# A change to a kernel

A Trainium2 kernel in raw Bass. Each change is traced through the code before it is run; then its result is given, and at the end why.

## The inputs

From the reference program:

~~~python
kernel_name = 'mk_xattn_ffn_d1_seqx_r4_9c85bd'
~~~

The reference program's inputs, by name, type and shape:

~~~text
x: float32 [8, 512, 256]
ctx_1024: float32 [8, 512, 256]
L0_xattn_Wq: float32 [256, 256]
L0_xattn_Wkv: float32 [256, 512]
L0_xattn_Wo: float32 [256, 256]
L0_xattn_rel_bias: float32 [32, 16]
L0_ffn_gate_weight: float32 [32, 256]
L0_ffn_e_score_correction_bias: float32 [32]
L0_ffn_experts_gate_up: float32 [32, 256, 256]
L0_ffn_experts_down: float32 [32, 256, 128]
L0_ffn_shared_gate_w: float32 [256, 256]
L0_ffn_shared_up_w: float32 [256, 256]
L0_ffn_shared_down_w: float32 [256, 256]
~~~

## The kernel

This version passes the check below. Parts that the changes do not touch are left out, as marked.

~~~python
import numpy as np
import concourse.bass as bass
import concourse.mybir as mybir
from contextlib import ExitStack
F32 = mybir.dt.float32
BF16 = mybir.dt.bfloat16
I32 = mybir.dt.int32
U32 = mybir.dt.uint32
ALU = mybir.AluOpType
ACT = mybir.ActivationFunctionType
X = mybir.AxisListType.X
P = 128
B, S, E = 8, 512, 256
H, D = 16, 16
TB = S // P
EC = E // P
# ... lines 17 to 32 left out
TABLES = HP * NEAR_W + 3 * HB * NEAR_W // 2
# ... lines 34 to 42 left out
NE, TOPK, NG, TOPG, SCALE = 32, 6, 8, 4, 2.5
GS = NE // NG
FI, SI = 128, 256
REG = B * S + P
PADS = NE * REG
ROWW = E + 2 * NE
TILES = 224
# ... lines 50 to 52 left out
    def __init__(self, sem, per=1, ahead=2):
        self.sem, self.per, self.ahead = sem, per, ahead
    def value(self, n, part=None):
        return (n + self.ahead) * self.per + (self.per if part is None else part)
def stand_alone(eng, passed):
    eng.sem_inc(passed, 1)
def build(nc, a, out):
    ctx = ExitStack()
    counts = []
    def sem(name):
        return ctx.enter_context(nc.semaphore(name))
    def count(name, per=1, ahead=2):
# ... lines 65 to 67 left out
    def dram(name, shape, dt):
        return nc.dram_tensor(name, shape, dt, kind="Internal").ap()
    with ctx:
        sc = dict(
            parts=dram("parts", [B, 2, E, 3, S], BF16),
            v=dram("v", [B, P, H // 4, TB, 4 * D], F32),
            diag=dram("diag", [H, P, DIAG + P], F32),
            krows=dram("krows", [KS - ROW_MAX, S], BF16),
            far=dram("far", [3, TB, H, S], BF16),
            negmax=dram("negmax", [B, 3, NS, P], BF16),
            x1=dram("x1", [B, P, TB, E], F32),
            slots=dram("slots", [PADS + P, ROWW], F32),
            tiletab=dram("tiletab", [3, P, 2], I32),
            y=dram("y", [NY, E], F32),
        )
        passed = sem("passed")
        c1, c2 = project_counts(count, sem), attend_counts(count, sem)
        c3, c4, c5 = route_counts(count, sem), expert_counts(count, sem), combine_counts(count, sem)
        with ExitStack() as held:
            ident = held.enter_context(nc.sbuf_tensor("ident", [P, P], F32))
            identb = held.enter_context(nc.sbuf_tensor("identb", [P, P], BF16))
            tiles = held.enter_context(nc.sbuf_tensor("tiles", [1, 3, 2 * P], I32))
            ready = held.enter_context(nc.sbuf_tensor("ready", [P, YR], I32))
            weights = held.enter_context(nc.sbuf_tensor("weights", [P, NE * WE], F32))
            near = weights[:, 0:HP * NEAR_W].rearrange("p (h w) -> p h w", h=HP)
            nearb = weights[:, HP * NEAR_W:TABLES].bitcast(BF16).rearrange("p (t h w) -> p t h w", t=3, h=HB)
            qs, ks = (weights[:, TABLES + i * H * S:TABLES + (i + 1) * H * S].bitcast(BF16)
                      .rearrange("p (u h s) -> p u h s", u=2, h=H) for i in range(2))
            spare = weights[:, TABLES + 2 * H * S:NE * WE]
            project(nc, a, sc, counts, sem, c1, c2, passed, ident, identb, near, weights[:, 0:2 * TB * S], qs, ks)
            with nc.sbuf_tensor("acc", [P, B, TB, E], F32) as acc:
                attend(nc, a, sc, c2, c3, passed, ident, identb, near, nearb, qs, ks, tiles, weights, c4["weights"], spare, acc, ready)
                experts(nc, a, sc, c4, c5, passed, ident, tiles, weights, acc, ready)
                combine(nc, a, sc, c5, passed, ident, acc, weights, out)
class Tables:
    def __init__(self, es, nc, a, sc, sem, ident, identb, banks, small, diagonals, rest, parts):
        def sb(name, shape, dt=F32):
            return es.enter_context(nc.sbuf_tensor("tb_" + name, shape, dt))
        self.a, self.sc, self.ident, self.identb = a, sc, ident, identb
        self.loaded, self.dve, self.pe, self.act, self.out = (sem("tb_" + n) for n in ("loaded", "dve", "pe", "act", "out"))
# ... lines 108 to 114 left out
    def load(self, sp):
        for dst, src in ((self.ident, "eye"), (self.rel, "rel_bias"), (self.oh_diag, "onehot_diag"), (self.oh_far, "onehot_far"),
                         (self.krows32, "krows")):
            sp.dma_start(dst[:, :], self.a[src]).then_inc(self.loaded, 16)
    def store(self, sp):
        sc = self.sc
        sp.wait_ge(self.act, 1)
        skewed = bass.AP(tensor=sc["diag"].tensor, offset=0, ap=[[P * (DIAG + P), H], [DIAG + P + 1, P], [1, DIAG]])
        sp.dma_start(skewed, self.ediag[:, :].rearrange("h (o i) -> h o i", o=1).to_broadcast([H, P, DIAG])).then_inc(self.out, 16)
# ... lines 124 to 128 left out
    def less_max(self, v):
        dve = self.dve
        v.wait_ge(self.loaded, 80)
        v.tensor_copy(self.identb[:, :], self.ident[:, :]).then_inc(dve, 1)
        v.reduce_max(self.relmax[:, :], self.rel[:, :], X).then_inc(dve, 1)
        v.wait_ge(dve, 2)
        v.tensor_scalar(self.frest[:, 0, 0:BUCKETS], self.rel[:, :], self.relmax[:, 0:1], None, ALU.subtract).then_inc(dve, 1)
# ... lines 136 to 157 left out
    def products(self, t):
        t.wait_ge(self.dve, 3)
        t.transpose(self.pt, self.frest[:, 0, 0:BUCKETS], self.ident[0:H, 0:H]).then_inc(self.pe, 1)
# ... lines 161 to 167 left out
def project_counts(count, sem):
    return dict(
        weights=sem("pr_weights"), near_in=sem("pr_near_in"), half=sem("pr_half"),
# ... lines 171 to 177 left out
def project(nc, a, sc, counts, sem, c, c2, passed, ident, identb, near, scratch, qs, ks):
    def pair(name, shape, dt=F32):
        return [es.enter_context(nc.sbuf_tensor(f"pr_{name}{u}", shape, dt)) for u in range(2)]
    with ExitStack() as es:
        wq = es.enter_context(nc.sbuf_tensor("wq", [P, EC, E], F32))
        wkv = es.enter_context(nc.sbuf_tensor("wkv", [P, EC, 2 * E], F32))
        half = es.enter_context(nc.sbuf_tensor("half", [P, TB], F32))
# ... lines 185 to 190 left out
        tables = Tables(es, nc, a, sc, sem, ident, identb, qk, tp[1], tp[0], scratch, ks[:, 1, :, :])
# ... lines 192 to 196 left out
        def _(sp):
            def load_x(n, u):
                sp.dma_start(x[u][:, :, :], x_rows[bass.ds(n, 1)].rearrange("o p t e -> (o p) t e")).then_inc(c["x_in"][u].sem, 16)
            def load_c(n, u):
                sp.dma_start(cT[u][:, :, :], cT_cols[bass.ds(n, 1)].rearrange("o p c s -> (o p) c s")).then_inc(c["c_in"][u].sem, 16)
            def step(n, u, last):
                if not last:
                    sp.wait_ge(c["xn"].sem, c["xn"].value(n))
                    load_x(n + 2, u)
                sp.wait_ge(c["part3"].sem, c["part3"].value(n))
                sp.dma_start(parts_d[bass.ds(n, 1)].rearrange("o p w s -> (o p) w s"),
                             parts[u][:, :, :, :].rearrange("p w t s -> p w (t s)")).then_inc(c["parts_out"][u].sem, 16)
                sp.wait_ge(c["v"].sem, c["v"].value(n))
                sp.dma_start(sc["v"][bass.ds(n, 1)].rearrange("o p g k w -> (o p) g k w"), vt[u][:, :, :, :]).then_inc(c["v_out"][u].sem, 16)
                if not last:
                    load_c(n + 2, u)
# ... lines 213 to 217 left out
            sp.dma_start(wq[:, :, :], a["wq"].rearrange("(c p) e -> p c e", p=P)).then_inc(c["weights"], 16)
            sp.dma_start(wkv[:, :, :], a["wkv"].rearrange("(c p) e -> p c e", p=P)).then_inc(c["weights"], 16)
# ... lines 220 to 227 left out
            for at_, h, width in runs(POOL_PAIRS):
                sp.dma_start(near[:, at_:at_ + width, :], sc["diag"][h:h + width, :, P - 1:P - 1 + NEAR_W].rearrange("h k j -> k h j")).then_inc(c["near_in"], 16)
# ... lines 230 to 233 left out
            for u in range(2):
                sp.dma_start(ks[ROW_MAX:KS, u, :, :], sc["krows"].rearrange("r (o s) -> r o s", o=1).to_broadcast([KS - ROW_MAX, H, S])).then_inc(c2["rows"], 16)
                sp.dma_start(qs[ROW_FAR:KS, u, :, :], sc["far"].rearrange("p k h s -> (p k) h s")).then_inc(c2["rows"], 16)
# ... lines 237 to 241 left out
        def _(g):
            g.memset(half[:, :], -0.5).then_inc(c["half"], 1)
            g.wait_ge(c["half"], 1)
            def body(n, u):
                g.wait_ge(c["stats"].sem, c["stats"].value(n))
                stand_alone(g, passed)
                g.tensor_scalar(var[u][:, :], mv[u][:, :, 1], EPS, None, ALU.add).then_inc(c["rstd"].sem, 1)
# ... lines 249 to 254 left out
        def _(v):
# ... lines 256 to 265 left out
            def normalise(n, u):
                v.wait_ge(c["rstd"].sem, c["rstd"].value(n))
                v.wait_ge(c["tp"].sem, c["tp"].value(n - 2))
                for t in range(TB):
                    v.tensor_scalar(xn[u][:, t, :], x[u][:, t, :], mv[u][:, t, 0:1], rstd[u][:, t:t + 1],
                                    ALU.subtract, ALU.mult).then_inc(c["xn"].sem, 1)
# ... lines 272 to 327 left out
        def _(t_):
# ... lines 329 to 362 left out
            t_.wait_ge(c["weights"], 32)
# ... lines 364 to 368 left out
def attend_counts(count, sem):
    return dict(
        once=sem("at_once"), rows=sem("at_rows"), raw_in=sem("at_raw_in"), near=sem("at_near"), near_rest=sem("at_near_rest"),
# ... lines 372 to 401 left out
def load_stacks(sp, sc, qs, ks, loaded, n, odd, half):
    heads = slice(H // 2 * half, H // 2 * (half + 1))
    for i, (qi, ki) in enumerate(TERMS):
        for k, dst, part in ((0, qs, qi), (1, ks, ki)):
            src = sc["parts"][bass.ds(n, 1), k, heads.start * D:heads.stop * D, part, :].rearrange("o (h d) s -> (o d) h s", d=D)
# ... lines 407 to 410 left out
def route_counts(count, sem):
    return dict(
        once=sem("rt_once"), init=sem("rt_init"), end=sem("rt_end"), pads=sem("rt_pads"), padrow=sem("rt_padrow"),
        tab=sem("rt_tab"), tiles=sem("rt_tiles"), dummy=sem("rt_dummy"), base_out=count("rt_base_out", 16),
# ... lines 415 to 417 left out
        cnt=count("rt_cnt"), up=count("rt_up", 2), silu=count("rt_silu", 2), h=count("rt_h", 4),
        dn=count("rt_dn", 2), base=count("rt_base", 2),
    )
R_SELECTED = 23
# ... lines 422 to 428 stand in the diff
            return es.enter_context(nc.sbuf_tensor("at_" + name, shape, dt))
        def rt(name, shape, dt=F32):
            return es.enter_context(nc.sbuf_tensor("rt_" + name, shape, dt))
        def pair(name, shape, dt=F32):
            return [rt(f"{name}{u}", shape, dt) for u in range(2)]
        def ps(name, shape, dt=F32):
            return es.enter_context(nc.psum_tensor("at_" + name, shape, dt))
        wo = sb("wo", [P, EC, E])
        vt = sb("vt", [P, TB, H, VW])
        vc = spare[:, 0:TB * E].rearrange("p (g k w) -> p g k w", g=H // 4, k=TB)
# ... lines 439 to 442 left out
        on = spare[:, TB * E:2 * TB * E].rearrange("p (t e) -> p t e", e=E)
        onT = sb("onT", [P, EC, S])
        x1 = [sb(f"x1_{u}", [P, TB, E]) for u in range(2)]
        nm, nmT = sb("nm", [P, NS]), sb("nmT", [NH2, 2, 3, P], BF16)
        gate, wsh, wsd = rt("gate", [P, EC, NE]), rt("wsh", [P, EC, 2 * SI]), rt("wsd", [P, SI // P, E])
        ebias, regions = rt("ebias", [P, NE]), rt("regions", [P, NE])
        before, ones = rt("before", [P, P], BF16), rt("ones", [P, P], BF16)
        before32, half = rt("before32", [P, P]), rt("half", [P, TB])
        rows, slots = pair("rows", [P, TB, ROWW]), pair("slots", [P, TB, TOPK], U32)
        pairs = [b[:, :, E:ROWW].rearrange("p t (e c) -> p t e c", c=2) for b in rows]
        rows_i = [b[:, :, :, 1].bitcast(I32) for b in pairs]
        xT = [acc[:, n, :, :].rearrange("p t (c q) -> p c t q", c=EC) for n in range(B)]
        nmean = rt("nmean", [P, TB])
        st, mv, var, rstd = rt("st", [P, TB, 6]), rt("mv", [P, TB, 2]), rt("var", [P, TB]), rt("rstd", [P, TB])
        ex, sig, sfc = rt("ex", [P, TB, NE]), rt("sig", [P, TB, NE]), rt("sfc", [P, TB, NE])
        gmax, gtop, gleft = rt("gmax", [P, TB, NG]), rt("gtop", [P, TB, 8]), rt("gleft", [P, TB, NG])
        cand, left, top = rt("cand", [P, TB, NE + 8]), rt("left", [P, TB, NE + 8]), rt("top", [P, TB, 8])
        selb, wgt = rt("selb", [P, TB + 1, NE], BF16), rt("wgt", [P, TB, NE + 1])
        wsum, winv = rt("wsum", [P, TB]), rt("winv", [P, TB])
        carry, key, ktop = rt("carry", [P, NE]), rt("key", [P, TB, NE]), rt("ktop", [P, TB, 8])
# ... lines 463 to 469 stand in the diff
        num, start, tab_i = rt("num", [P, 2]), rt("start", [P, 2]), rt("tab_i", [P, 3, 2], I32)
        sp_ = [ps(f"s{i}", [P, S]) for i in range(3)]
        st_ = [ps(f"st{i}", [P, S]) for i in range(3)]
        op = ps("o", [P, S])
        mp = ps("m", [P, TB, P])
        flat_m = mp[:, :, :].rearrange("p a b -> p (a b)")
        m_lg, m_cnt = flat_m[:, 0:TB * NE].rearrange("p (t e) -> p t e", e=NE), flat_m[:, 0:(TB + 1) * NE].rearrange("p (t e) -> p t e", e=NE)
        m_sel = flat_m[:, 2 * P:3 * P]
        up, down = [(st_[0], st_[1]), (st_[2], sp_[0])], [b[:, :].rearrange("p (t e) -> p t e", e=E) for b in sp_[1:3]]
        block = es.enter_context(nc.Block())
        x_rows = a["x"].rearrange("(b t p) e -> b p t e", b=B, t=TB)
        pieces = [("up", 0, 0), ("up", 0, 1)]
# ... lines 482 to 492 stand in the diff
                sp.wait_ge(c["nmT"].sem, c["nmT"].value(n, 4 * (i + 1)))
                sp.dma_start(sc["negmax"][n:n + 1, :, NH2 * i:NH2 * (i + 1)].rearrange("o t c q -> (o c) t q"),
                             nmT[:, i, :, :]).then_inc(c["nm_out"][i].sem, 16)
                sp.wait_ge(c["nm_out"][i].sem, c["nm_out"][i].value(n))
                sp.dma_start(qs[ROW_MAX:ROW_FAR, n % 2, H // 2 * i:H // 2 * (i + 1), :].rearrange("t h s -> t (h s)"),
# ... lines 498 to 511 left out
            load_stacks(sp, sc, qs, ks, c["stack"], 0, 0, 1)
            maxima(0, 0)
            load_stacks(sp, sc, qs, ks, c["stack"], 1, 1, 0)
            for dst_, src in ((gate, a["gateT"].rearrange("(c p) e -> p c e", p=P)), (wsh, a["shared"]), (wsd, a["shared_dn"]),
                              (ebias, a["ebias"].to_broadcast([P, NE])),
                              (regions, a["regions"]), (before32, a["before"])):
                sp.dma_start(dst_[tuple(slice(None) for _ in dst_.shape)], src).then_inc(r["once"], 16)
            for n in range(B):
# ... lines 520 to 522 left out
                maxima(n, 1)
                if n + 1 < B:
                    sp.wait_ge(c["st"].sem, c["st"].value(n - 1))
                    load_stacks(sp, sc, qs, ks, c["stack"], n + 1, (n + 1) % 2, 1)
# ... lines 527 to 532 stand in the diff
                if n + 1 < B:
                    maxima(n + 1, 0)
            sp.wait_ge(c["st"].sem, c["st"].value(B - 1))
            sp.wait_ge(c["mul"].sem, c["mul"].value(B - 1))
            for i in range(B):
                part = slice(i * (NE // B * WE), (i + 1) * (NE // B * WE))
                if i == B - 2:
# ... lines 540 to 553 stand in the diff
            sp.wait_ge(r["pads"], 16 * NE)
        @block.vector
        def _(v):
            def row_max(n, j):
                v.wait_ge(c["s"].sem, c["s"].value(n, j + 1))
                if j % NH2 == 0:
                    v.wait_ge(c["nmp"].sem, c["nmp"].value(n - 1, j // NH2 + 1))
                v.reduce_max(nm[:, j:j + 1], sp_[j % 3][:, :], X, negate=True).then_inc(c["mx"].sem, 1)
# ... lines 562 to 572 left out
            def divide(n, g):
                v.wait_ge(c["op"].sem, c["op"].value(n, g + 1))
                heads = mp[:, :, :].rearrange("p t (h w) -> p t h w", w=VW)
                v.wait_ge(c["on"].sem, c["on"].value(n, g))
# ... lines 577 to 579 left out
                v.tensor_tensor(on[:, :, 4 * g * D:4 * (g + 1) * D].rearrange("p t (h d) -> p t h d", d=D), heads[:, :, :, 0:D],
                                rc[:, :, :].rearrange("p t (h o) -> p t h o", o=1).to_broadcast([P, TB, 4, D]), ALU.mult).then_inc(c["on"].sem, 1)
            def add_residual(n, i):
# ... lines 583 to 586 left out
                v.tensor_add(half_, mp[:, :, :].rearrange("p a b -> p (a b)").rearrange("p (t e) -> p t e", e=E), half_).then_inc(c["x1"].sem, 1)
# ... lines 588 to 598 left out
            def gate_hidden(b, i):
# ... lines 600 to 602 left out
                v.scalar_tensor_tensor(h[b % 2][:, i, :], sg[i], 1.0, g[:, :], ALU.add, ALU.mult).then_inc(r["h"].sem, 1)
                v.wait_ge(r["h"].sem, r["h"].value(b, 2 * i + 1))
                v.scalar_tensor_tensor(h[b % 2][:, i, :], h[b % 2][:, i, :], 0.5, u[:, :], ALU.mult, ALU.mult).then_inc(r["h"].sem, 1)
            def choose(b):
                k, u = r["r"], b % 2
                done = [0]
                def step(*ops):
                    if done[0]:
                        v.wait_ge(k.sem, k.value(b, done[0]))
                    if len(ops) == TB:
                        stand_alone(v, passed)
                    for op in ops:
                        op().then_inc(k.sem, 1)
                        done[0] += 1
# ... lines 617 to 659 left out
                step(lambda: v.tensor_tensor(carry[:, :], carry[:, :], m_cnt[:, TB, :], ALU.add),
                     lambda: v.tensor_tensor(key[:, :, :], m_sel.rearrange("p (t e) -> p t e", e=NE), key[:, :, :], ALU.mult))
# ... lines 662 to 665 left out
                step(lambda: v.tensor_scalar(slots[u][:, :, :], ktop[:, :, 0:TOPK], -1.0, None, ALU.add))
                assert done[0] == R_STEPS, done
            def tables():
                end = r["end"]
                done = [0]
                def step(op):
                    if done[0]:
                        v.wait_ge(end, done[0])
                    op().then_inc(end, 1)
                    done[0] += 1
# ... lines 676 to 683 stand in the diff
                step(lambda: v.tensor_tensor_scan(ends[:, :], ntile[:, :], nil[:, :], 0.0, ALU.add, ALU.add))
                step(lambda: v.tensor_tensor(ind[:, :, :], i3(index[:, :]), e3(ends[:, :]), ALU.is_ge))
                step(lambda: v.tensor_reduce(num[:, :], ind[:, :, :], X, ALU.add))
                step(lambda: v.tensor_tensor(ind2[:, :, :], ind[:, :, :], e3(ntile[:, :]), ALU.mult))
                step(lambda: v.tensor_reduce(start[:, :], ind2[:, :, :], X, ALU.add))
                step(lambda: v.tensor_scalar(tab_i[:, 1, :], num[:, :], float(NE - 1), float(WE), ALU.min, ALU.mult))
                step(lambda: v.tensor_scalar(tab_i[:, 2, :], num[:, :], float(NE - 1), 2.0, ALU.min, ALU.mult))
# ... lines 691 to 696 stand in the diff
                step(lambda: v.tensor_scalar(ready[:, :], ready[:, :], 1.0, 16.0, ALU.max, ALU.mult))
                assert done[0] == T_LAST and YR == 8
            choices = {}
            def choosing(b, steps):
                if b not in choices:
# ... lines 702 to 735 left out
            def tail():
                for k in range(len(pieces) + 1):
# ... lines 738 to 752 left out
                        choosing(B - 1, 4)
                        tables()
                    if k >= 1:
                        what, b, i = pieces[k - 1]
                        if what == "up":
                            gate_hidden(b, i)
            for j in range(NH2):
                row_max(0, j)
            for j in range(NH2, NS - 4 * CATCH_UP):
                if j == NH2 + 2:
                    split_max(0, 0)
                row_max(0, j)
# ... lines 765 to 771 stand in the diff
            tail()
        @block.scalar
        def _(s):
            def exp(n, k):
                s.wait_ge(c["pv"].sem, c["pv"].value(n, (k - 4) // 2 + 1))
# ... lines 777 to 802 left out
            def logits_exp(b):
# ... lines 804 to 807 left out
                s.add(ex[:, :, :], ex[:, :, :], 1.0).then_inc(r["ex"].sem, 1)
# ... lines 809 to 812 left out
            def shared_out(b, i):
                s.wait_ge(r["dn"].sem, r["dn"].value(b, i + 1))
                s.copy(acc[:, b, 2 * i:2 * i + 2, :], down[i]).then_inc(r["base"].sem, 1)
# ... lines 816 to 852 left out
            def near_part(p):
                for i in range(len(PE_PAIRS)):
                    if p:
                        s.wait_ge(c["near_rest"], (p - 1) * len(PE_PAIRS) + i + 1)
                    s.copy(nearb[:, p, 2 * i:2 * i + 2, :], raw[i]).then_inc(c["near"], 1)
            s.wait_ge(c["raw_in"], 16 * len(PE_PAIRS))
            near_part(0)
            for h_ in range(0, HP, 2):
                s.activation(near[:, h_:h_ + 2, :], near[:, h_:h_ + 2, :], ACT.Exp).then_inc(c["near"], 1)
# ... lines 862 to 870 left out
        def _(g_):
            def near_bias(n, k):
# ... lines 873 to 875 left out
                g_.wait_ge(c["ex"].sem, c["ex"].value(n, 2 * k + 2))
                g_.tensor_tensor(pr[k % 4][:, :, lo:hi], pr[k % 4][:, :, lo:hi], near[:, h_:h_ + 2, at:at + hi - lo],
                                 ALU.mult).then_inc(c["mul"].sem, 1)
            def norm(b):
                g_.wait_ge(r["stats"].sem, r["stats"].value(b))
                stand_alone(g_, passed)
                g_.tensor_scalar(var[:, :], mv[:, :, 1], EPS, None, ALU.add).then_inc(r["rstd"].sem, 1)
                g_.wait_ge(r["rstd"].sem, r["rstd"].value(b, 1))
                g_.tensor_tensor(rstd[:, :], var[:, :], half[:, :], ALU.pow).then_inc(r["rstd"].sem, 1)
                g_.wait_ge(r["xn"].sem, r["xn"].value(b - 1))
                g_.tensor_scalar(nmean[:, :], mv[:, :, 0], -1.0, None, ALU.mult).then_inc(r["shift"].sem, 1)
                g_.wait_ge(r["rstd"].sem, r["rstd"].value(b))
                g_.wait_ge(r["shift"].sem, r["shift"].value(b, 1))
                g_.tensor_tensor(nmean[:, :], nmean[:, :], rstd[:, :], ALU.mult).then_inc(r["shift"].sem, 1)
            def scatter(b, i):
                t, j = i // TOPK, i % TOPK
                if i == 0:
                    g_.wait_ge(r["r"].sem, r["r"].value(b))
# ... lines 894 to 896 left out
            def near_rest(p):
                for i in range(len(PE_PAIRS)):
                    g_.wait_ge(c["near"], i + 1 + p * (len(PE_PAIRS) + HP // 2))
                    g_.tensor_tensor(raw[i], raw[i], nearb[:, p, 2 * i:2 * i + 2, :], ALU.subtract).then_inc(c["near_rest"], 1)
            init = r["init"]
            g_.memset(vt[:, :, :, D:VW], 0.0).then_inc(c["v_ones"], 1)
            g_.wait_ge(c["v_ones"], 1)
            g_.memset(vt[:, :, :, D:D + 1], 1.0).then_inc(c["v_ones"], 1)
            near_rest(0)
            g_.memset(half[:, :], -0.5).then_inc(init, 1)
            g_.memset(ones[:, :], 1.0).then_inc(init, 1)
            g_.memset(cand[:, :, :], SENT).then_inc(init, 1)
            g_.memset(selb[:, :, :], 0.0).then_inc(init, 1)
            g_.memset(first_row[:, 1:NE], 0.0).then_inc(init, 1)
            g_.memset(nil[:, :], 0.0).then_inc(init, 1)
            g_.memset(padrow[:, :], 0.0).then_inc(init, 1)
            g_.memset(wgt[:, :, NE:NE + 1], 1e-20).then_inc(init, 1)
            g_.iota(first_row[:, 0:1], [[0, 1]], base=-1, channel_multiplier=TB * TOPK, allow_small_or_imprecise_dtypes=True).then_inc(init, 1)
            g_.iota(index[:, :], [[1, 2]], base=0, channel_multiplier=2, allow_small_or_imprecise_dtypes=True).then_inc(init, 1)
            g_.iota(ring[:, :], [[-1, YR]], base=YR - 1, channel_multiplier=0, allow_small_or_imprecise_dtypes=True).then_inc(init, 1)
            g_.wait_ge(init, 11)
            near_rest(1)
            g_.memset(padrow[:, E:ROWW].rearrange("p (e c) -> p e c", c=2)[:, :, 1].bitcast(I32), 1 << 20).then_inc(r["padrow"], 1)
            g_.wait_ge(c["near"], NEAR_DONE)
            for n in range(B):
                for k in range(CH):
                    if ON_POOL[k]:
                        near_bias(n, k)
# ... lines 925 to 938 left out
            for u in range(2):
                g_.wait_ge(r["scat"][u].sem, r["scat"][u].value(B // 2 - 1))
        @block.tensor
        def _(t):
            def scores(n, j):
# ... lines 944 to 949 left out
                t.matmul(sp_[j % 3][:, :], qs[0:KQ, n % 2, h_, qb * P:(qb + 1) * P], ks[0:KQ, n % 2, h_, :], start=True, stop=True).then_inc(c["s"].sem, 1)
# ... lines 951 to 992 left out
                    t.wait_ge(c["on"].sem, c["on"].value(n))
# ... lines 994 to 1009 left out
            def maxima_back(n, i, misc_free):
# ... lines 1011 to 1013 left out
                t.transpose(mp[0:NH2, 0, :], nm[:, NH2 * i:NH2 * (i + 1)], ident[:, :]).then_inc(c["nmp"].sem, 1)
# ... lines 1015 to 1044 left out
            def shared_down(b, i):
                t.wait_ge(r["h"].sem, r["h"].value(b))
                t.wait_ge(r["base"].sem, r["base"].value(b - 1, i + 1))
# ... lines 1048 to 1072 left out
                                    t.wait_ge(c["on"].sem, c["on"].value(n - 1, 3)))
# ... lines 1074 to 1076 left out
                                                      t.wait_ge(c["on"].sem, c["on"].value(n - 1, 3))))
# ... lines 1078 to 1082 left out
                            rows_back(n - 1, RT_XT.index(k), lambda: t.wait_ge(c["on"].sem, c["on"].value(n, 2)))
# ... lines 1084 to 1086 left out
                        count(n - 2, lambda: t.wait_ge(c["on"].sem, c["on"].value(n, 1)))
                    if k == AT_MAX_BACK and not last:
                        maxima_back(n + 1, 0, counted if n >= 2 else lambda: t.wait_ge(c["on"].sem, c["on"].value(n, 1)))
# ... lines 1090 to 1101 left out
                                t.wait_ge(c["on"].sem, c["on"].value(n, g))
# ... lines 1103 to 1111 left out
                        o_back(B - 1, 3, lambda: t.wait_ge(c["on"].sem, c["on"].value(B - 1, 3)))
# ... lines 1113 to 1132 left out
                scores(0, j)
            t.wait_ge(c["once"], 16)
            t.wait_ge(c["rows"], 64)
            t.wait_ge(c["near"], NEAR_DONE)
            maxima_back(0, 0, lambda: None)
            for j in range(NH2, NS - 4 * CATCH_UP):
                scores(0, j)
            t.wait_ge(r["init"], 13)
            for n in range(B):
                batch(n)
            tail()
XR = 16
YR = 8
WE = (EC * 2 * FI) + E
def expert_counts(count, sem):
    def each(name, per=1, ahead=2, ring=2):
        return [count(f"ex_{name}{u}", per, ahead) for u in range(ring)]
    return dict(
        weights=sem("ex_weights"), x1_in=sem("ex_x1_in"), sums=sem("ex_sums"), x_in=each("x_in", 16, ring=XR), y_out=each("y_out", 16, 0, YR),
        tp=each("tp"), xT=each("xT"), up=each("up"), silu=each("silu"), h=each("h"),
        ht=each("ht"), hT=each("hT"), dn=each("dn"), y=each("y"), wi=each("wi"),
    )
def result_rows(sc):
    return sc["y"].rearrange("(n p t j) e -> n p t (j e)", t=TB, j=TOPK, p=P)
def result_buffers(weights):
    return [weights[:, u * TB * TOPK * E:(u + 1) * TB * TOPK * E].rearrange("p (t j e) -> p t j e", t=TB, j=TOPK) for u in range(CR)]
def load_results(sp, sc, c, y, n):
    for k, tiles in zip(c["y_in"][n % CR], (slice(0, TB // 2), slice(TB // 2, TB))):
        sp.dma_start(y[n % CR][:, tiles, :, :].rearrange("p t j e -> p t (j e)"), result_rows(sc)[n, :, tiles]).then_inc(k.sem, 16)
def experts(nc, a, sc, c, c5, passed, ident, tiles, weights, acc, ready):
    with ExitStack() as es:
        def ring(k, name, shape, dt=F32):
            return [es.enter_context(nc.sbuf_tensor(f"ex_{name}{u}", shape, dt)) for u in range(k)]
        def banks(name):
            return [es.enter_context(nc.psum_tensor(f"ex_{name}{u}", [P, 512], F32)) for u in range(2)]
        x, xT = ring(XR, "x", [P, ROWW]), ring(2, "xT", [P, EC, P])
        wi = ring(XR, "wi", [P, 2])
        x1 = es.enter_context(nc.sbuf_tensor("ex_res", [P, B, TB, E], F32))
        sg, h, hT, y = ring(2, "sg", [P, FI]), ring(2, "h", [P, FI]), ring(2, "hT", [FI, P]), ring(YR, "y", [P, E])
        tp, up, hp, dp = banks("tp"), banks("up"), banks("hp"), banks("dp")
        tp_, up_ = [b[:, 0:E].rearrange("p (c q) -> p c q", c=EC) for b in tp], [b[:, 0:2 * FI].rearrange("p (c i) -> p c i", c=2) for b in up]
        block = es.enter_context(nc.Block())
        U = XR
        def step(name, v):
            return c[name][v % len(c[name])]
        def fixed(it):
            return lambda name, v: step(name, v).value((U * it + v) // len(c[name]))
        def loop(eng, body, peel=1):
            for n in range(peel * U):
                body(n % U, n // U, fixed(n // U), n < U, False)
            with eng.Fori(peel, TILES // U - 1) as it:
                held = {}
# ... lines 1185 to 1197 left out
        def _(sp):
            def load(n, u):
                sp.dma_start(x[u][:, :], sc["slots"][bass.ds(entry(sp, 0, n, PADS), P), :]).then_inc(c["x_in"][u].sem, 16)
# ... lines 1201 to 1247 left out
        def _(v):
            def weigh(w, at, used):
                v.wait_ge(step("dn", w).sem, at("dn", w))
                v.wait_ge(step("wi", w).sem, at("wi", w))
                if used:
                    v.wait_ge(step("y_out", w).sem, at("y_out", w - YR))
                v.tensor_scalar(y[w % YR][:, :], dp[w % 2][:, 0:E], wi[w % U][:, 0:1], None, ALU.mult).then_inc(step("y", w).sem, 1)
            def choice(n, u, at, used):
                column = entry(v, 2, n, 2 * (NE - 1))
                v.wait_ge(step("x_in", u).sem, at("x_in", u))
                if used:
                    v.wait_ge(step("y_out", u).sem, at("y_out", u - U))
                v.tensor_copy(wi[u][:, :], x[u][:, bass.ds(column + E, 2)]).then_inc(step("wi", u).sem, 1)
            def body(u, it, at, first, last):
                w = u - 2
                choice(it * U + u, u, at, not first)
                v.wait_ge(step("silu", u).sem, at("silu", u))
                v.tensor_tensor(h[u % 2][:, :], sg[u % 2][:, :], up_[u % 2][:, 1, :], ALU.mult).then_inc(step("h", u).sem, 1)
                if w >= 0 or not first:
                    weigh(w, at, not first or w >= YR)
                if last:
                    part = slice(u % 2 * TB // 2, (u % 2 + 1) * TB // 2)
                    v.wait_ge(c["x1_in"], 16 * B)
                    v.tensor_tensor(acc[:, u // 2, part, :], acc[:, u // 2, part, :], x1[:, u // 2, part, :], ALU.add).then_inc(c["sums"], 1)
# ... lines 1272 to 1275 left out
        def _(t):
            def x_back(v, at):
                t.wait_ge(step("x_in", v).sem, at("x_in", v))
                for i in range(EC):
                    last = t.transpose(tp_[v % 2][:, i, :], x[v % U][:, i * P:(i + 1) * P], ident[:, :])
# ... lines 1281 to 1289 left out
            held = {}
            def h_back(v, at):
                t.wait_ge(step("h", v).sem, at("h", v))
                t.transpose(hp[v % 2][:, 0:P], h[v % 2][:, :], ident[:, :]).then_inc(step("ht", v).sem, 1)
# ... lines 1294 to 1310 left out
            t.wait_ge(c["weights"], 16 * B)
            loop(t, body)
            end = fixed(TILES // U - 1)
# ... lines 1314 to 1319 left out
def combine_counts(count, sem):
    return dict(y_in=[[count(f"co_y_in{u}{i}", 16) for i in range(2)] for u in range(CR)], out=sem("co_out"),
                add=count("co_add", ADDS), rest=count("co_rest", 2))
ADDS = CV + 2
def combine(nc, a, sc, c, passed, ident, acc, weights, out):
    U = CR
    with ExitStack() as es:
        y = result_buffers(weights)
        rest = [[es.enter_context(nc.psum_tensor(f"co_rest{u}{i}", [P, 2 * E], F32)) for i in range(2)] for u in range(2)]
# ... lines 1329 to 1331 left out
        def _(sp):
            for n in range(EARLY, B):
                if n >= U:
                    sp.wait_ge(c["add"].sem, c["add"].value(n - U))
                load_results(sp, sc, c, y, n)
        @block.scalar
        def _(s):
            for n in range(B):
                s.wait_ge(c["add"].sem, c["add"].value(n))
                s.dma_start(out_rows[n], acc[:, n, :, :]).then_inc(c["out"], 16)
            s.wait_ge(c["out"], 16 * B)
        @block.vector
        def _(v):
            for n in range(B):
                for k in c["y_in"][n % U]:
                    v.wait_ge(k.sem, k.value(n // U))
                for j in range(CV):
                    if j:
                        v.wait_ge(c["add"].sem, c["add"].value(n, j))
                    v.tensor_tensor(acc[:, n, :, :], acc[:, n, :, :], y[n % U][:, :, j, :], ALU.add).then_inc(c["add"].sem, 1)
                v.wait_ge(c["add"].sem, c["add"].value(n, CV))
                for half in range(2):
                    at = slice(half * TB // 2, (half + 1) * TB // 2)
                    v.wait_ge(c["rest"].sem, c["rest"].value(n, half + 1))
                    v.tensor_tensor(acc[:, n, at, :], acc[:, n, at, :], rest[n % 2][half][:, :].rearrange("p (t e) -> p t e", e=E), ALU.add).then_inc(c["add"].sem, 1)
        @block.tensor
        def _(t):
            for n in range(B):
                for k in c["y_in"][n % U]:
                    t.wait_ge(k.sem, k.value(n // U))
                if n >= 2:
                    t.wait_ge(c["add"].sem, c["add"].value(n - 2))
# ... lines 1364 to 1367 left out
def shape_constants():
    bucket = np.searchsorted(BUCKET_STARTS, np.arange(S), side="right") - 1
    rel = P - 1 - NEAR_LO - np.arange(DIAG)
    of = np.where(rel > 0, BUCKETS // 2, 0) + bucket[np.abs(rel)]
# ... lines 1372 to 1377 left out
    return dict(
        eye=np.eye(P, dtype=np.float32), onehot_diag=onehot_diag, onehot_far=onehot_far, krows=krows,
        before=np.triu(np.ones((P, P), np.float32), 1),
        regions=np.broadcast_to(np.arange(NE, dtype=np.float32)[None, :] * REG, (P, NE)).copy(),
    )
def arrays_of(i):
# ... lines 1384 to 1387 left out
    return dict(
# ... lines 1389 to 1392 left out
        experts=t(np.concatenate([gu.reshape(NE, 2 * FI, EC, P).transpose(3, 0, 2, 1).reshape(P, NE, -1),
# ... lines 1394 to 1408 left out
~~~

## The check

Each version is built for the chip and then run in the instruction-level simulator with its race detector on. The run must end, and the outputs must be finite and agree with the reference within bounds. A version can fail by a data race, a semaphore race, a deadlock, NaN or inf, wrong values, a read of memory that it has not written, or a refusal by the build. The simulator fills memory that was never written with NaN and refuses most reads of bytes that still belong to an earlier tile.

## Change 1, to the kernel above

~~~diff
--- before.py
+++ after.py
@@ -422,7 +422,8 @@
 R_CHOSEN = 27
 R_COUNTED = 34
 R_STEPS = 39
-T_LAST = 19
+T_LAST = 24
+PAD_BY = 5
 def attend(nc, a, sc, c, r, passed, ident, identb, near, nearb, qs, ks, tiles, weights, weights_in, spare, acc, ready):
     with ExitStack() as es:
         def sb(name, shape, dt=F32):
@@ -463,7 +464,7 @@
         first_row, nil = rt("first_row", [P, NE]), rt("nil", [P, NE])
         h = [pr[u] for u in range(2)]
         sg = [pr[2 + u][:, 0, :] for u in range(2)]
-        padrow, padidx = rt("padrow", [P, ROWW]), rt("padidx", [P, NE], I32)
+        padrow, step_ = rt("padrow", [P, ROWW]), rt("step", [P, NE])
         held, ends, ntile, nti = rt("held", [P, NE]), rt("ends", [P, NE]), rt("ntile", [P, NE]), rt("nti", [P, NE], I32)
         index, ind, ind2 = rt("index", [P, 2]), rt("ind", [P, 2, NE]), rt("ind2", [P, 2, NE])
         ring = rt("ring", [P, YR])
@@ -482,11 +483,6 @@
         for n in range(1, B):
             pieces += [("up", n, 0), ("down", n - 1, 0), ("up", n, 1), ("down", n - 1, 1)]
         pieces += [("down", B - 1, 0), ("down", B - 1, 1)]
-        def pad(eng, experts):
-            with eng.Fori(experts.start // 4, experts.stop // 4) as e4:
-                for e in range(4):
-                    at = eng.value_load(padidx[0:1, bass.ds(e4 * 4 + e, 1)], min_val=0, max_val=PADS - P)
-                    eng.dma_start(sc["slots"][bass.ds(at, P), :], padrow[:, :]).then_inc(r["pads"], 16)
         @block.sync
         def _(sp):
             def maxima(n, i):
@@ -527,6 +523,11 @@
                 residual(n)
                 if n >= 1:
                     store(n - 1)
+                if n == 1:
+                    sp.wait_ge(r["padrow"], 1)
+                    sp.dma_start(sc["slots"][PADS:PADS + P, :], padrow[:, :]).then_inc(r["dummy"], 16)
+                for e in range(PAD_BY * (n - 1), min(PAD_BY * n, NE)) if n >= 1 else ():
+                    sp.dma_start(sc["slots"][e * REG:e * REG + P, :], padrow[:, :]).then_inc(r["pads"], 16)
                 if n + 2 < B:
                     sp.wait_ge(c["st"].sem, c["st"].value(n, CH))
                     load_stacks(sp, sc, qs, ks, c["stack"], n + 2, n % 2, 0)
@@ -540,14 +541,10 @@
                     sp.wait_ge(c["onp"].sem, c["onp"].value(B - 1))
                 sp.dma_start(weights[:, part], a["experts"][:, part]).then_inc(weights_in, 16)
             store(B - 1)
-            sp.wait_ge(r["padrow"], 1)
-            sp.dma_start(sc["slots"][PADS:PADS + P, :], padrow[:, :]).then_inc(r["dummy"], 16)
             sp.wait_ge(r["end"], T_LAST)
             sp.dma_start(sc["tiletab"].rearrange("w p c -> p w c"), tab_i[:, :, :]).then_inc(r["tab"], 16)
-            pad(sp, range(NE // 2))
             sp.wait_ge(r["tab"], 16)
             sp.dma_start(tiles[:, :, :], sc["tiletab"].rearrange("w p c -> (w p c)").rearrange("(o w i) -> o w i", o=1, w=3)).then_inc(r["tiles"], 16)
-            pad(sp, range(NE // 2, NE))
             sp.wait_ge(c["x1_out"].sem, c["x1_out"].value(B - 1))
             sp.wait_ge(r["tiles"], 16)
             sp.wait_ge(r["dummy"], 16)
@@ -676,8 +673,7 @@
                 e3 = lambda ap: ap.rearrange("p (o e) -> p o e", o=1).to_broadcast([P, 2, NE])
                 i3 = lambda ap: ap.rearrange("p (c o) -> p c o", o=1).to_broadcast([P, 2, NE])
                 v.wait_ge(r["r"].sem, r["r"].value(B - 1))
-                step(lambda: v.tensor_scalar(padidx[:, :], carry[:, :], -1.0, None, ALU.add))
-                step(lambda: v.scalar_tensor_tensor(held[:, :], carry[:, :], -1.0, regions[:, :], ALU.add, ALU.subtract))
+                step(lambda: v.scalar_tensor_tensor(held[:, :], carry[:, :], -float(P + 1), regions[:, :], ALU.add, ALU.subtract))
                 step(lambda: v.tensor_scalar(nti[:, :], held[:, :], float(P - 1), None, ALU.add))
                 step(lambda: v.tensor_scalar(nti[:, :], nti[:, :], 7, None, ALU.logical_shift_right))
                 step(lambda: v.tensor_copy(ntile[:, :], nti[:, :]))
@@ -691,6 +687,12 @@
                 step(lambda: v.tensor_sub(start[:, :], index[:, :], start[:, :]))
                 step(lambda: v.tensor_scalar(start[:, :], start[:, :], float(P), None, ALU.mult))
                 step(lambda: v.scalar_tensor_tensor(start[:, :], num[:, :], float(REG), start[:, :], ALU.mult, ALU.add))
+                step(lambda: v.memset(step_[:, NE - 1:NE], float(PADS)))
+                step(lambda: v.tensor_sub(step_[:, 0:NE - 1], carry[:, 1:NE], carry[:, 0:NE - 1]))
+                step(lambda: v.tensor_tensor(ind2[:, :, :], ind[:, :, :], e3(step_[:, :]), ALU.mult))
+                step(lambda: v.tensor_reduce(num[:, :], ind2[:, :, :], X, ALU.add))
+                step(lambda: v.tensor_scalar(num[:, :], num[:, :], carry[:, 0:1], -float(P + 1), ALU.add, ALU.add))
+                step(lambda: v.scalar_tensor_tensor(start[:, :], start[:, :], float(P), num[:, :], ALU.add, ALU.min))
                 step(lambda: v.tensor_scalar(tab_i[:, 0, :], start[:, :], float(PADS), None, ALU.min))
                 step(lambda: v.tensor_scalar(ready[:, :], ring[:, :], ends[:, NE - 1:NE], None, ALU.add))
                 step(lambda: v.tensor_scalar(ready[:, :], ready[:, :], 3, None, ALU.logical_shift_right))
@@ -765,7 +767,7 @@
             v.wait_ge(r["init"], 11)
             v.wait_ge(r["once"], 6 * 16)
             v.tensor_copy(before[:, :], before32[:, :]).then_inc(r["init"], 1)
-            v.tensor_scalar(carry[:, :], regions[:, :], 1.0, None, ALU.add).then_inc(r["init"], 1)
+            v.tensor_scalar(carry[:, :], regions[:, :], float(P + 1), None, ALU.add).then_inc(r["init"], 1)
             v.wait_ge(r["init"], 13)
             for n in range(B):
                 batch(n)
~~~

### Trace

1. Hunks, in order.
 - `T_LAST` goes from 19 to 24, and `PAD_BY = 5` is new.
 - `padidx` (I32, [P, NE]) goes and `step_` (F32, [P, NE]) comes, both 4·NE = 128 bytes per partition.
 - The helper `pad` with its `Fori` and `value_load` goes.
 - The sync loop over n gains the dummy store at n == 1 and static pad stores to `slots[e*REG : e*REG+P]` on `r["pads"]`.
 - The tail loses the padrow wait, the dummy store and both `pad` calls.
 - `tables()` loses the `padidx` step, and `held` subtracts P+1.
 - Six steps are added on `step_`, `ind2`, `num` and `start`.
 - `carry` starts at regions + 129 instead of regions + 1.

2. Layout of slots. REG = 4096 + 128 = 4224 and PADS = 32·4224 = 135168. `slots[u] = ktop - 1` and `carry` is the next slot plus one. The first token of expert e now lands on e·4224 + 128. With 4096 tokens the last lands on e·4224 + 4223, inside the region. For e = 31 that is 135167 = PADS − 1, just below the dummy rows. Rows e·4224 to e·4224+127 are never token rows, so the pad stores and the scatters touch disjoint rows. The selected keys stay positive (at least 129), and all keys stay below 2^24, hence exact in fp32.

3. Do the pad stores count to 16·NE? For n = 1 the range is 0..4, for n = 4 it is 15..19, for n = 7 it is range(30, 32). The ranges join without gap or overlap: 32 stores, 512 increments. The only printed wait on them is `sp.wait_ge(r["pads"], 16 * NE)`, the full total, so no partial count across DMAs in flight is used. `dummy` gets 16 and its wait of 16 stays.

4. Does `sp.wait_ge(r["padrow"], 1)` at n == 1 close a cycle? The increment is on the gpsimd memset after `near_rest(1)`, before `g_.wait_ge(c["near"], NEAR_DONE)` and before the n loop of gpsimd. Its inputs are `init` 11 and the `near` copies of the scalar engine, which stand before batch work. The sync engine reaches n == 1 only behind `residual(1)` and `store(0)`, which belong to attention progress. No printed line makes padrow depend on sync's n == 1.

5. Is padrow whole at that point? `g_.memset(padrow, 0.0)` is the seventh of the eleven increments of `init` (seven memsets, wgt, three iotas). `g_.wait_ge(init, 11)` precedes the index memset of 1 << 20, and that one raises `padrow`. Later pad stores are on the same issuing engine behind the same wait, so each reads finished bytes, and no printed line writes padrow afterwards.

6. Step count of `tables()`. Before: padidx, held, nti, nti, ntile (5), then ends, ind, num, ind2, start, tab 1, tab 2 (12), then sub, mult, stt, tab 0, ready, ready, ready (19). After: 19 − 1 + 6 = 24 = T_LAST. The assert holds and sync waits for the last step. Every step waits for all earlier ones through `end`, so the same-engine read-after-write hazard on VectorE is fenced.

7. Values. `held` = carry − 129 − regions = the token count, as before. `ind[c, e]` is index ≥ ends[e], monotone in e, and its sum is the expert number num. The sum of `ind2 = ind * step_` telescopes to carry[num] − carry[0] for num ≤ 31. Adding carry[0] − 129 gives carry[num] − 129 = end − 128, where end is the exclusive end of the expert's tokens. `start + P` is e·4224 + 128 + 128k. The minimum pulls the last tile back so that it ends at end.

8. Trips by hand. Expert 3 with 37 tokens: start = min(12672 + 128, 12800 + 37 − 128) = 12709, so the tile holds 91 pad rows and 37 tokens, all written. Expert 3 with 300 tokens: k = 0 gives min(12800, 12972) = 12800; k = 1 gives 12928; k = 2 gives min(13056, 12972) = 12972, rows to 13100. All rows lie inside the tokens. An empty expert is passed over because its ends equals the previous one. Unused tiles have num = 32: the second operand is carry[31] − 129 + 135168 ≥ PADS, the first is at least PADS + 128, and the clamp gives PADS, the dummy rows.

9. Is `num` or `ind2` overwritten too early? `tab_i[:, 1]`, `tab_i[:, 2]` and the `REG` multiply consume num before the new `tensor_reduce` writes it, and the old ind2 was reduced into start earlier. `step_` is written whole: column 31 by the memset, 0..30 by the subtract. The pointer scalar `carry[:, 0:1]` beside an immediate is legal, and all operands are fp32 in SBUF starting at partition 0.

10. The overlap needs care. In the 300-token example rows 12972..13055 are read by both tile k = 1 and tile k = 2. Each copy carries the same destination index, so the same rows of `y` are written twice, by neighbouring tiles. The result per row is the same, since weights, expert and input row are the same, and only the column in the matmul differs. The values therefore agree whichever write lands last.

11. Are the two writes ordered? `y_out` has a ring of YR = 8, and printed waits reuse a buffer only 8 tiles later, so tiles k and k + 1 may be in flight together. The Trainium skill says nothing orders DMAs across the 16 engines. Its warning on a repeated scatter index within one DMA says one writer's data lands, which here is the same data. As an access pair it is an unordered write-write on DRAM. The issuing lines of the y scatter are left out, so the detector's view of rows chosen by data cannot be settled here. Several slot scatters are also outstanding in the passing code, so whole-tensor treatment of such writes is not in use. Either rows are resolved exactly or these destinations are not compared.

12. Remaining readers. `load` in `experts` reads `slots` at a tile start up to PADS. Sync waits for all pads and gpsimd for both `scat` counts before the block ends, so both kinds of rows have landed. Tile count is at most 24576/128 + 32 = 224 = TILES, unchanged, and `ready` depends only on `ends`, also unchanged.

13. Weighing. Counts, addresses, fences and pad coverage all close, with no wrong value and no unwritten row. The riskiest new access is the duplicate scatter into `y` from overlapping tiles of one expert. Its values are closed by the identical rows, its order by no printed line. A data race is the one serious alternative. The forecast is that the version passes, with that reservation.

Verdict before the run: it passes the check (chance of passing: 66 in 100).

### Result

The version failed with a data race.

~~~text
RaceCondition: Single-core race (core 0)
WRITE(y) without proper synchronization with prior op WRITE(y) that updates ex_y_out0 to 32, but this WRITE only waited on ex_y_out0 >= 16. Both are SDMA packets (numbered per (queue, engine) ring, over the whole run, in the order their producers registered them): prior is packet #200 on SWDGE queue 0 (qPoolDynamic) engine 3; current is packet #201 on SWDGE queue 0 (qPoolDynamic) engine 0: different SDMA engines of one queue, and nothing but a waited semaphore orders packets across engines. Remedy: wait the earlier DMA's semaphore before issuing the later one, or keep every packet of one desti [cut]
Prior Instruction I-11373 :  PL DMACopy out=[dt.float32@y_set:[[256, 24576], [1, 256]]] in=[dt.float32@ex_y0_set:[[256, 128], [1, 256]], dt.uint32@ex_wi8_set+1:[[2, 128], [1, 1]], R[Pool_val_24575_11371]] queue=qPoolDynamic mode=Copy oob_is_err=False cce_op=AluOpType.bypass single_packet=False ant_dge_precooked=False  update:S[ex_y_out0]+=16
Current Instruction I-11378 :  PL DMACopy out=[dt.float32@y_set:[[256, 24576], [1, 256]]] in=[dt.float32@ex_y1_set:[[256, 128], [1, 256]], dt.uint32@ex_wi9_set+1:[[2, 128], [1, 1]], R[Pool_val_24575_11376]] queue=qPoolDynamic mode=Copy oob_is_err=False cce_op=AluOpType.bypass single_packet=False ant_dge_precooked=False  update:S[ex_y_out1]+=16
~~~

## Trying a fix

Steps 10, 11 and 13 found it. The message's prior write, `I-11373` from `ex_y0`, and its current write, `I-11378` from `ex_y1`, are neighbouring tiles' scatters into `y`, on engines 3 and 0 of the Pool queue. The second waited for `ex_y_out0` at 16, not 32. The message's remedy is cut. The minimum in `start` repeats token rows. A repair must give each token row to one tile, which spends the overlap on the front pad rows instead.

~~~diff
--- before.py
+++ after.py
@@ -423,5 +423,5 @@
 R_COUNTED = 34
 R_STEPS = 39
-T_LAST = 24
+T_LAST = 20
 PAD_BY = 5
 def attend(nc, a, sc, c, r, passed, ident, identb, near, nearb, qs, ks, tiles, weights, weights_in, spare, acc, ready):
@@ -681,17 +681,13 @@
                 step(lambda: v.tensor_tensor(ind[:, :, :], i3(index[:, :]), e3(ends[:, :]), ALU.is_ge))
                 step(lambda: v.tensor_reduce(num[:, :], ind[:, :, :], X, ALU.add))
-                step(lambda: v.tensor_tensor(ind2[:, :, :], ind[:, :, :], e3(ntile[:, :]), ALU.mult))
-                step(lambda: v.tensor_reduce(start[:, :], ind2[:, :, :], X, ALU.add))
                 step(lambda: v.tensor_scalar(tab_i[:, 1, :], num[:, :], float(NE - 1), float(WE), ALU.min, ALU.mult))
                 step(lambda: v.tensor_scalar(tab_i[:, 2, :], num[:, :], float(NE - 1), 2.0, ALU.min, ALU.mult))
-                step(lambda: v.tensor_sub(start[:, :], index[:, :], start[:, :]))
-                step(lambda: v.tensor_scalar(start[:, :], start[:, :], float(P), None, ALU.mult))
-                step(lambda: v.scalar_tensor_tensor(start[:, :], num[:, :], float(REG), start[:, :], ALU.mult, ALU.add))
                 step(lambda: v.memset(step_[:, NE - 1:NE], float(PADS)))
-                step(lambda: v.tensor_sub(step_[:, 0:NE - 1], carry[:, 1:NE], carry[:, 0:NE - 1]))
+                step(lambda: v.scalar_tensor_tensor(held[:, :], ends[:, :], -float(P), carry[:, :], ALU.mult, ALU.add))
+                step(lambda: v.tensor_sub(step_[:, 0:NE - 1], held[:, 1:NE], held[:, 0:NE - 1]))
                 step(lambda: v.tensor_tensor(ind2[:, :, :], ind[:, :, :], e3(step_[:, :]), ALU.mult))
                 step(lambda: v.tensor_reduce(num[:, :], ind2[:, :, :], X, ALU.add))
-                step(lambda: v.tensor_scalar(num[:, :], num[:, :], carry[:, 0:1], -float(P + 1), ALU.add, ALU.add))
-                step(lambda: v.scalar_tensor_tensor(start[:, :], start[:, :], float(P), num[:, :], ALU.add, ALU.min))
+                step(lambda: v.tensor_scalar(num[:, :], num[:, :], held[:, 0:1], -float(P + 1), ALU.add, ALU.add))
+                step(lambda: v.scalar_tensor_tensor(start[:, :], index[:, :], float(P), num[:, :], ALU.mult, ALU.add))
                 step(lambda: v.tensor_scalar(tab_i[:, 0, :], start[:, :], float(PADS), None, ALU.min))
                 step(lambda: v.tensor_scalar(ready[:, :], ring[:, :], ends[:, NE - 1:NE], None, ALU.add))
~~~

A start becomes `carry[num] - 129 - 128 * (ends[num] - index)`. An expert's tiles end at its last token without overlap, and its first tile reaches back over fewer than 128 written pad rows. With 300 tokens, expert 3 starts at 12716, 12844 and 12972. Unused tiles still clamp to `PADS`. Five steps go and one comes, so 24 becomes 20. The values stay exact in fp32. The remaining risk is a left-out reader or a race that this one hid. Chance of passing: 88 in 100.

The patched version stopped with an error in the simulator.

~~~text
AssertionError: Failed: RuntimeValue(val=RegisterHandle(name="SP_tmp_load_tiles_10396", engine=SP), min_val=None, max_val=None, guaranteed_mod_val=0, out_of_modulus=1) is within [0, 135168] failed: -84 not in [0, 135168]
~~~

### A second try, on top of the first

The run shows that the cause holds but the patch fell short: its constant was wrong, and the run stopped before the `y` scatters could be judged. `carry` is the next slot plus one, so the exclusive end of an expert's tokens is `carry - 1`, and `carry - 129` is already the start of its last tile. That tile has `ends[num] - index` equal to 1, so multiplying the difference by `-P` takes off one tile by itself. The patched step took off `P + 1` as well, placing every used tile 128 rows low. The message's -84 fits expert 0: 44 lies in its front rows, and 44 - 128 = -84. The term has to be -1 alone, in the step that adds `held[:, 0:1]`. `held` keeps its `P + 1` in the first step, where it forms the token count.

~~~diff
--- before.py
+++ after.py
@@ -688,5 +688,5 @@
                 step(lambda: v.tensor_tensor(ind2[:, :, :], ind[:, :, :], e3(step_[:, :]), ALU.mult))
                 step(lambda: v.tensor_reduce(num[:, :], ind2[:, :, :], X, ALU.add))
-                step(lambda: v.tensor_scalar(num[:, :], num[:, :], held[:, 0:1], -float(P + 1), ALU.add, ALU.add))
+                step(lambda: v.tensor_scalar(num[:, :], num[:, :], held[:, 0:1], -1.0, ALU.add, ALU.add))
                 step(lambda: v.scalar_tensor_tensor(start[:, :], index[:, :], float(P), num[:, :], ALU.mult, ALU.add))
                 step(lambda: v.tensor_scalar(tab_i[:, 0, :], start[:, :], float(PADS), None, ALU.min))
~~~

Each start is now `carry[num] - 1 - 128 * (ends[num] - index)`, at least one row above `e * REG`. Expert 3 with 300 tokens gets 13100 - 384 = 12716, then 12844 and 12972, ending at 13100 with no row shared. Unused tiles still exceed `PADS` and clamp to it. The step count stays 20. What remains is a race that the earlier stops hid, for instance on left-out lines that read `slots` or `y`. Chance of passing: 90 in 100.

The patched version passed the check.

The run confirms disjoint tiles and the corrected constant: a cure, with no wait added (not run on a chip). Early pad stores stay. The claim that a repair "must give each token row to one tile" is too strong, as a wait between the scatters would also order them. The first forecast's "starts at 12716, 12844 and 12972" was false for its patch, which gave 12588, 12716 and 12844. The second try's "The run shows that the cause holds" was too strong as well: that run stopped at the load of a start, before the `y` scatters could be judged, so only the last run bears the cause out. The removed steps were not tested alone.

## Why change 1 failed

As the message puts it, nothing but a waited semaphore orders packets across engines; the Trainium skill's page "DMA: Bandwidth & Descriptors" likewise names the completion semaphore as the ordering a kernel author has. Before the change, tiles stepped by `float(P)` from the start of each region and shared no row, so their scatters needed no order.

On a chip both writes should carry the same value: same input row, expert and weight. Either order would leave the same row, so the checker alone likely objects (not run).

The trace in hindsight. Step 11 went wrong, after step 10 had found the cause: "the same rows of `y` are written twice, by neighbouring tiles". Step 11 then closed the order with "Either rows are resolved exactly or these destinations are not compared". The first branch is itself a race here. That several slot scatters are outstanding in the passing code tells nothing in favour of this pair, since those go to distinct rows. Equal values answer the wrong-values question, not the race.

The printed code was enough to find the shared rows, and the printed waits on `y_out` reach back `YR` or `U` tiles, not to the tile just before. Step 13 named this access the riskiest and admitted "its order by no printed line", yet forecast a pass. The counts in steps 3, 6, 7 and 8 hold on recount.

The front pads that step 2 describes already allowed the patched version's layout: the first tile can reach back over them, and the later ones follow without overlap.

To carry over. When a change lets neighbouring tiles overlap and their results are scattered by index, check that each destination row is still sent once or that the later scatter waits for the earlier one's semaphore. Identical data does not remove the race the checker reports.
